# A change to a kernel

A Trainium2 kernel in Tile for eight cores. Each change is traced through the code before it is run; then its result is given, and at the end why.

## The inputs

From the reference program:

~~~python
kernel_name = 'mk_sandwich_d1_jaxref_r4_4ada02'
~~~

The reference program's inputs, by name, type and shape, before any split over the cores:

~~~text
L0_attn_x: bfloat16 [2, 2048, 256]
L0_attn_g: bfloat16 [1]
L0_attn_uv_w: bfloat16 [1152, 256]
L0_attn_gamma: bfloat16 [2, 128]
L0_attn_beta: bfloat16 [2, 128]
L0_attn_w_rel: bfloat16 [511]
L0_attn_o_w: bfloat16 [256, 512]
L0_attn_res_scale: bfloat16 [256]
L0_ffn_gate_weight: bfloat16 [32, 256]
L0_ffn_e_score_correction_bias: bfloat16 [32]
L0_ffn_experts_gate_up: bfloat16 [32, 256, 256]
L0_ffn_experts_down: bfloat16 [32, 256, 128]
L0_ffn_shared_gate_w: bfloat16 [256, 256]
L0_ffn_shared_up_w: bfloat16 [256, 256]
L0_ffn_shared_down_w: bfloat16 [256, 256]
~~~

## The kernel

This version passes the check below.

~~~python
import numpy as np
import ml_dtypes
from contextlib import ExitStack
from concourse import mybir, bass
from concourse.libnrt import PhysicalAddress, get_dma_mask_from_physical, logical_to_physical_core_id
BF = mybir.dt.bfloat16
F = mybir.dt.float32
AF = mybir.ActivationFunctionType
OP = mybir.AluOpType
AX = mybir.AxisListType
L, D, E, S, NE, I, T = 2048, 256, 512, 128, 32, 128, 512
P = 128
NEG = -1e30
CT = ((0,), (1,), (2,), (3,))
CN = (128, 128, 128, 128)
def input_shard_spec():
    return {"L0_attn_x": ("core_a", ("core_b", "hbm"), None)}
def _rope_table():
    half = S // 2
    freq = (10000.0 ** (np.arange(half) / half)).astype(np.float32)
    pos = np.arange(L, dtype=np.float32)
    ang = (pos[:, None] * freq[None]).astype(np.float32).astype(np.float64)
    c, s = np.cos(ang), np.sin(ang)
    t = np.concatenate([c, s], 1).reshape(4, 4, P, 128)
    return np.ascontiguousarray(t.transpose(0, 2, 1, 3)).reshape(4, P, 512).astype(ml_dtypes.bfloat16)
def _targets(arm):
    me = arm.logical % 4
    out = []
    for d in range(1, 4):
        dst = logical_to_physical_core_id(arm.logical - me + (me ^ d), arm.node_id_4, trn_type="TRN2")
        mask = get_dma_mask_from_physical(arm.pa.phys, dst)
        assert mask == 0xFFFF and dst // 8 == arm.pa.phys // 8
        out.append((dst, mask))
    return out
def kernel(tc, ins, outs):
    nc = tc.nc
    cs_d = nc.inline_tensor(_rope_table(), name="ropetab")
    eye = np.eye(P).astype(ml_dtypes.bfloat16)
    id_d = nc.inline_tensor(eye, name="eye")
    flag_d = nc.inline_tensor(np.repeat(np.array([[0.0], [0.0], [0.0], [1.0]] * 2, dtype=np.float32), P, 1), name="qflag")
    rev_d = nc.dram_tensor("wext", [1024], BF)
    comb_d = [nc.dram_tensor("combd%d" % i, [NE, n], BF) for i, n in enumerate(CN)]
    xb = ins["L0_attn_x"][0]
    uvw = ins["L0_attn_uv_w"]
    pid = nc.scalar.partition_id()
    quarter = nc.scalar.snap(pid % 4)
    def bcast1(ap, n):
        return ap.rearrange("(o a) -> o a", o=1).to_broadcast([P, n])
    with ExitStack() as es:
        cst = es.enter_context(tc.tile_pool(name="cst", bufs=1))
        work = es.enter_context(tc.tile_pool(name="work", bufs=2))
        work3 = es.enter_context(tc.tile_pool(name="work3", bufs=4))
        psA = es.enter_context(tc.tile_pool(name="psA", bufs=4, space=bass.MemoryType.PSUM))
        psB = es.enter_context(tc.tile_pool(name="psB", bufs=2, space=bass.MemoryType.PSUM))
        psC = es.enter_context(tc.tile_pool(name="psC", bufs=2, space=bass.MemoryType.PSUM))
        def bankA(dt=F):
            return psA.tile([P, 512 if dt == F else 1024], dt, name="bankA", tag="bankA")
        def bankB(dt=F):
            return psB.tile([P, 512 if dt == F else 1024], dt, name="bankB", tag="bankB")
        def bankC(dt=F):
            return psC.tile([P, 512 if dt == F else 1024], dt, name="bankC", tag="bankC")
        uvT = cst.tile([P, 2, 1152], BF, name="uvT")
        xo = cst.tile([P, 4, D], BF, name="xo")
        csq = cst.tile([P, 4, 128], BF, name="csq")
        ident = cst.tile([P, P], BF, name="ident")
        gb = cst.tile([P, 2, 2, S], BF, name="gb")
        gsc = cst.tile([P, 1], BF, name="gsc")
        w510 = cst.tile([P, 1], BF, name="w510")
        flg = cst.tile([P, 1], F, name="flg")
        rsc = cst.tile([P, D], BF, name="rsc")
        ebias = cst.tile([P, NE], BF, name="ebias")
        Tb = cst.tile([P, 4, 512], BF, name="Tb", tag="Tb")
        w8 = cst.tile([P, 8], BF, name="w8")
        xv = xb.rearrange("(t p) h -> p t h", p=P)
        nc.sync.dma_start(out=xo[:, 0:2, :], in_=xv[:, 0:2, :])
        nc.sync.dma_start(out=xo[:, 2:4, :], in_=xv[:, 2:4, :])
        nc.sync.dma_start_transpose(out=uvT[:, :, 512:1152], in_=uvw[512:1152, :])
        nc.sync.dma_start_transpose(out=uvT[:, :, 0:512], in_=uvw[0:512, :])
        nc.gpsimd.dma_start(out=gsc[:], in_=bcast1(ins["L0_attn_g"][:], 1))
        nc.gpsimd.dma_start(out=gb[:, 0], in_=ins["L0_attn_gamma"][:, :].rearrange("(o a) s -> o a s", o=1).to_broadcast([P, 2, S]))
        nc.gpsimd.dma_start(out=gb[:, 1], in_=ins["L0_attn_beta"][:, :].rearrange("(o a) s -> o a s", o=1).to_broadcast([P, 2, S]))
        nc.scalar.dma_start(out=ident[:], in_=id_d[:, :])
        nc.scalar.dma_start(out=w510[:], in_=bcast1(ins["L0_attn_w_rel"][510:511], 1))
        nc.scalar.dma_start(out=csq[:], in_=cs_d[bass.ds(quarter, 1), :, :].rearrange("o p (t s) -> p (o t) s", t=4))
        nc.scalar.dma_start(out=flg[:], in_=flag_d[bass.ds(pid, 1), :].rearrange("o p -> p o"))
        nc.sync.dma_start(out=rsc[:], in_=bcast1(ins["L0_attn_res_scale"][:], D))
        nc.sync.dma_start(out=ebias[:], in_=bcast1(ins["L0_ffn_e_score_correction_bias"][:], NE))
        owT = cst.tile([P, 4, D], BF, name="owT")
        gtT = cst.tile([P, 2, NE], BF, name="gtT")
        sgT = cst.tile([P, 2, 256], BF, name="sgT")
        suT = cst.tile([P, 2, 256], BF, name="suT")
        sdT = cst.tile([P, 2, 256], BF, name="sdT")
        guT = cst.tile([P, 2, 8192], BF, name="guT")
        dnT = cst.tile([P, 8192], BF, name="dnT")
        def late_loads():
            guf = ins["L0_ffn_experts_gate_up"][:, :, :].rearrange("e i h -> (e i) h")
            dnf = ins["L0_ffn_experts_down"][:, :, :].rearrange("e h i -> (e h) i")
            def gu(c):
                r = slice(c * 2048, (c + 1) * 2048)
                nc.sync.dma_start_transpose(out=guT[:, :, r], in_=guf[r, :])
            def dn(c):
                r = slice(c * 2048, (c + 1) * 2048)
                nc.sync.dma_start_transpose(out=dnT[:, r].rearrange("p (o f) -> p o f", o=1), in_=dnf[r, :])
            nc.sync.dma_start_transpose(out=owT[:], in_=ins["L0_attn_o_w"][:, :])
            nc.sync.dma_start_transpose(out=gtT[:], in_=ins["L0_ffn_gate_weight"][:, :])
            gu(0)
            nc.sync.dma_start_transpose(out=sgT[:], in_=ins["L0_ffn_shared_gate_w"][:, :])
            nc.sync.dma_start_transpose(out=suT[:], in_=ins["L0_ffn_shared_up_w"][:, :])
            gu(1)
            gu(2)
            nc.sync.dma_start_transpose(out=sdT[:], in_=ins["L0_ffn_shared_down_w"][:, :])
            gu(3)
            for c in range(4):
                dn(c)
        mhalf = cst.tile([P, 8], F, name="mhalf")
        ones = cst.tile([P, P], BF, name="ones")
        nc.vector.memset(ones[:], 1.0)
        isq = float(1.0 / np.sqrt(np.float32(S)))
        bk = cst.tile([P, 1], F, name="bk")
        wf = cst.tile([P, 1], F, name="wf")
        cnt = [0]
        def small(n):
            cnt[0] += 1
            return cst.tile([P, n], F, name="sm%d" % cnt[0])
        def stats(srcs):
            n = len(srcs)
            cnt[0] += 1
            mv = cst.tile([P, n, 2], F, name="mv%d" % cnt[0])
            st = work.tile([P, n, 6], F, name="bnst%d" % n)
            for k, s in enumerate(srcs):
                nc.vector.bn_stats(st[:, k, :], s)
            for k in range(n):
                nc.vector.bn_aggr(mv[:, k, :], st[:, k, :])
            return mv
        def rms_scale(var, n):
            a, b, r = small(n), small(n), small(n)
            nc.vector.tensor_scalar(a[:], var, scalar1=1e-5, scalar2=1e-10, op0=OP.add, op1=OP.mult)
            nc.vector.tensor_tensor(a[:], a[:], var, op=OP.max)
            nc.gpsimd.tensor_tensor(b[:], a[:], mhalf[:, 0:n], op=OP.pow)
            nc.vector.tensor_scalar(r[:], b[:], scalar1=gsc[:, 0:1], scalar2=None, op0=OP.mult)
            return r
        def ln_scale(var, n):
            a, r = small(n), small(n)
            nc.vector.tensor_scalar(a[:], var, scalar1=1e-5, scalar2=None, op0=OP.add)
            nc.gpsimd.tensor_tensor(r[:], a[:], mhalf[:, 0:n], op=OP.pow)
            return r
        def shift(mv, r, n):
            b = small(n)
            nc.vector.scalar_tensor_tensor(b[:], mv[:, :, 0], -1.0, r[:], op0=OP.mult, op1=OP.mult)
            return b
        def normed(out, src, r, b, k):
            nc.scalar.activation(out, src, AF.Identity, scale=r[:, k:k + 1], bias=b[:, k:k + 1])
        def weave(*lists):
            lists = [list(l) for l in lists]
            while any(lists):
                for l in lists:
                    if l:
                        l.pop(0)()
        def rope(m, cs_, a, n, r1):
            g_ = gb[:, 0, a:a + 1, :].to_broadcast([P, n, S])
            b_ = gb[:, 1, a:a + 1, :].to_broadcast([P, n, S])
            r2 = work.tile([P, n, S], BF, name="roper2%d" % n)
            c_ = cs_[:, :, 0:64].rearrange("p t (o s) -> p t o s", o=1).to_broadcast([P, n, 2, 64])
            s_ = cs_[:, :, 64:128].rearrange("p t (o s) -> p t o s", o=1).to_broadcast([P, n, 2, 64])
            r0 = work.tile([P, n, S], BF, name="roper0%d" % n)
            mv = r0[:].rearrange("p t (o s) -> p t o s", o=2)
            tt = nc.vector.tensor_tensor
            return [
                lambda: tt(r0[:], m[:], g_, op=OP.mult),
                lambda: tt(r0[:], r0[:], b_, op=OP.add),
                lambda: tt(r1[:].rearrange("p t (o s) -> p t o s", o=2), mv, c_, op=OP.mult),
                lambda: tt(r2[:].rearrange("p t (o s) -> p t o s", o=2), mv, s_, op=OP.mult),
                lambda: tt(r1[:, :, 0:64], r1[:, :, 0:64], r2[:, :, 64:128], op=OP.subtract),
                lambda: tt(r1[:, :, 64:128], r1[:, :, 64:128], r2[:, :, 0:64], op=OP.add),
            ]
        def flip(r1, out, n=4, act=False):
            pt = bankA(BF)
            for t in range(n):
                nc.tensor.transpose(pt[:, t * P:(t + 1) * P], r1[:, t, :], ident)
            if act:
                nc.scalar.copy(out, pt[:, 0:n * P])
            else:
                nc.vector.tensor_copy(out, pt[:, 0:n * P])
        kown = cst.tile([P, 512], BF, name="kown")
        krem = cst.tile([P, 3, 512], BF, name="krem")
        vown = cst.tile([P, 4, 512], BF, name="vown")
        vrem = cst.tile([P, 4, 4, 512], BF, name="vrem", tag="vrem")
        xc = cst.tile([P, 4, D], BF, name="xc")
        xcT = cst.tile([P, 4, 2, P], BF, name="xcT")
        xno = cst.tile([P, 4, D], BF, name="xno")
        xnoT = cst.tile([P, 2, T], BF, name="xnoT")
        qT = cst.tile([P, T], BF, name="qT")
        uT = cst.tile([P, 4, T], BF, name="uT")
        mvo = cst.tile([P, 4, 2], F, name="mvo")
        class Own:
            def __init__(self, t0, n):
                self.t0, self.n, self.sl = t0, n, slice(t0 * P, (t0 + n) * P)
            def centred(self):
                st = work.tile([P, self.n, 6], F, name="bno%d" % self.n)
                self.pt = bankA(BF)
                for t in range(self.n):
                    nc.vector.bn_stats(st[:, t, :], xo[:, t, :])
                for t in range(self.n):
                    nc.vector.bn_aggr(mvo[:, t, :], st[:, t, :])
            def shifted(self, t):
                nc.vector.tensor_scalar(xc[:, t, :], xo[:, t, :], scalar1=mvo[:, t, 0:1], scalar2=None, op0=OP.subtract)
                for h in range(2):
                    nc.tensor.transpose(self.pt[:, (2 * t + h) * P:(2 * t + h + 1) * P], xc[:, t, h * P:(h + 1) * P], ident)
            def lift(self, t, eng):
                (eng.copy if eng is nc.scalar else eng.tensor_copy)(xcT[:, t:t + 2, :, :].rearrange("p t h c -> p (t h c)"), self.pt[:, t * 256:(t + 2) * 256])
            def scale(self):
                n = self.n
                mv = mvo[:, self.t0:self.t0 + n, :]
                a, b, r = small(n), small(n), small(n)
                self.r = r
                def last():
                    nc.vector.tensor_tensor(a[:], a[:], mv[:, :, 1], op=OP.max)
                    nc.gpsimd.tensor_tensor(b[:], a[:], mhalf[:, 0:n], op=OP.pow)
                    nc.gpsimd.tensor_scalar(r[:], b[:], scalar1=gsc[:, 0:1], scalar2=None, op0=OP.mult)
                return [lambda: nc.vector.tensor_scalar(a[:], mv[:, :, 1], scalar1=1e-10, scalar2=1e-15, op0=OP.mult, op1=OP.add), last]
            def norm(self):
                def one(k):
                    t = self.t0 + k
                    nc.vector.tensor_scalar(xno[:, t, :], xo[:, t, :], scalar1=mvo[:, t, 0:1], scalar2=self.r[:, k:k + 1], op0=OP.subtract, op1=OP.mult)
                return [lambda k=k: one(k) for k in range(self.n)]
            def flipx(self):
                n = self.n
                pt = bankB(BF)
                for h in range(2):
                    for k in range(n):
                        nc.tensor.transpose(pt[:, (h * n + k) * P:(h * n + k + 1) * P], xno[:, self.t0 + k, h * P:(h + 1) * P], ident)
                nc.vector.tensor_copy(xnoT[:, :, self.sl], pt[:, 0:2 * n * P].rearrange("p (h t) -> p h t", h=2))
            def base(self):
                pq = bankA()
                n = self.n
                for k in range(n):
                    for h in range(2):
                        nc.tensor.matmul(pq[:, k * P:(k + 1) * P], xcT[:, k, h, :], uvT[:, h, 1024:1152], start=(h == 0), stop=(h == 1))
                self.b = cst.tile([P, n, S], BF, name="base")
                for k in range(n):
                    nc.scalar.activation(self.b[:, k, :], pq[:, k * P:(k + 1) * P], AF.Silu, scale=self.r[:, k:k + 1])
            def rope(self, a):
                r1 = cst.tile([P, self.n, S], BF, name="roped%d" % a)
                return r1, rope(self.b, csq, a, self.n, r1)
            def v(self, t):
                pv = bankB()
                for h in range(2):
                    nc.tensor.matmul(pv[:], xcT[:, t, h, :], uvT[:, h, 512:1024], start=(h == 0), stop=(h == 1))
                nc.scalar.activation(vown[:, t, :], pv[:], AF.Silu, scale=self.r[:, t:t + 1])
            def u(self):
                n = self.n * P
                m = 512 // n
                for e0 in range(0, 4, m):
                    pu = bankB()
                    for e in range(e0, e0 + m):
                        for h in range(2):
                            nc.tensor.matmul(pu[:, (e - e0) * n:(e - e0 + 1) * n], uvT[:, h, e * P:(e + 1) * P], xnoT[:, h, self.sl], start=(h == 0), stop=(h == 1))
                    nc.scalar.activation(uT[:, e0:e0 + m, self.sl], pu[:, 0:m * n].rearrange("p (e t) -> p e t", e=m), AF.Silu)
        xlr = cst.tile([P, 4, D], F, name="xlr")
        def residual(t0, n):
            lro = ln_scale(mvo[:, t0:t0 + n, 1], n)
            for k in range(n):
                t = t0 + k
                nc.gpsimd.tensor_scalar(xlr[:, t, :], xo[:, t, :], scalar1=mvo[:, t, 0:1], scalar2=lro[:, k:k + 1], op0=OP.subtract, op1=OP.mult)
                nc.gpsimd.tensor_tensor(xlr[:, t, :], xlr[:, t, :], rsc[:], op=OP.mult)
        class Attn:
            def __init__(self, ck):
                self.ck, self.n, self.i0 = ck, CN[ck], CT[ck][0] * P
                self.g = 512 // self.n
                self.units = (0, 1, 2, 3)
                self.av = None
                self.K = {}
            def scores(self, u):
                n, i0 = self.n, self.i0
                ps = bankC()
                b = self.units[u]
                for k in range(4):
                    o = ps[:, k * n:(k + 1) * n]
                    kk = krem[:, b - 1, k * P:(k + 1) * P] if b else kown[:, k * P:(k + 1) * P]
                    nc.tensor.matmul(o, kk, qT[:, i0:i0 + n], start=True, stop=(b != 3))
                    if b == 3:
                        hi = 511 - i0
                        lo = hi - n
                        nc.tensor.matmul(o, ident[:], Td[:, k, hi:(lo if lo >= 0 else None):-1], start=False, stop=True)
                r = work3.tile([P, 512], BF, name="rr")
                nc.scalar.activation(r[:], ps[:], AF.Relu, scale=isq, bias=bk[:, 0:1])
                K = work3.tile([P, 512], BF, name="KK")
                nc.vector.tensor_tensor(K[:], r[:], r[:], op=OP.mult)
                self.K[u] = K
            def values(self, u):
                n = self.n
                if self.av is None:
                    self.av = [bankA() for _ in range(n // P)]
                s = self.units[u]
                for k in range(4):
                    vv = vrem[:, s - 1, k, :] if s else vown[:, k, :]
                    first = u == 0 and k == 0
                    last = u == len(self.units) - 1 and k == self.g - 1
                    for e in range(4):
                        b, o = (e * n) // 512, (e * n) % 512
                        nc.tensor.matmul(self.av[b][:, o:o + n], vv[:, e * P:(e + 1) * P], self.K[u][:, k * n:(k + 1) * n],
                                         start=(first and o == 0), stop=(last and o + n == 512), skip_group_check=True)
            def finish(self):
                n, i0 = self.n, self.i0
                uo = cst.tile([P, 4, n], BF, name="uo%d" % self.ck)
                m = 512 // n
                for b in range(len(self.av)):
                    nc.vector.tensor_tensor(uo[:, m * b:m * (b + 1), :], self.av[b][:].rearrange("p (a i) -> p a i", a=m), uT[:, m * b:m * (b + 1), i0:i0 + n], op=OP.mult)
                return uo
        x1 = cst.tile([P, 4, D], F, name="x1")
        late = {}
        gms, mks = [], []
        for ck in range(len(CT)):
            gms.append(cst.tile([P, 12], F, name="gm%d" % ck))
            mks.append(cst.tile([P, NE + 2], F, name="mk%d" % ck))
        ebh = cst.tile([P, NE], F, name="ebh")
        def post(ck, uo, res):
            ts_ = CT[ck]
            t0, nt, n = ts_[0], len(ts_), CN[ck]
            po = bankB()
            for k in range(nt):
                for e in range(4):
                    nc.tensor.matmul(po[:, k * D:(k + 1) * D], uo[:, e, k * P:(k + 1) * P], owT[:, e, :], start=(e == 0), stop=(e == 3))
            y = work.tile([P, nt, D], F, name="y%d" % nt, tag="y")
            nc.vector.tensor_tensor(y[:], po[:, 0:nt * D].rearrange("p (t h) -> p t h", t=nt), xlr[:, t0:t0 + nt, :], op=OP.add)
            mv = stats([y[:, k, :] for k in range(nt)])
            ry = ln_scale(mv[:, :, 1], nt)
            yield
            z = work.tile([P, nt, D], F, name="z%d" % nt, tag="z")
            if ck:
                by = shift(mv, ry, nt)
            for k in range(nt):
                if ck:
                    normed(z[:, k, :], y[:, k, :], ry, by, k)
                else:
                    nc.vector.tensor_scalar(z[:, k, :], y[:, k, :], scalar1=mv[:, k, 0:1], scalar2=ry[:, k:k + 1], op0=OP.subtract, op1=OP.mult)
            nc.vector.tensor_tensor(x1[:, t0:t0 + nt, :], z[:], xo[:, t0:t0 + nt, :], op=OP.add)
            mv = stats([x1[:, t, :] for t in ts_])
            rz = ln_scale(mv[:, :, 1], nt)
            yield
            if ck:
                bz = shift(mv, rz, nt)
            x2 = work.tile([P, nt, D], F, name="x2%d" % nt, tag="x2")
            xh = work.tile([P, nt, D], BF, name="xh%d" % nt, tag="xh")
            xl = work.tile([P, nt, D], BF, name="xl%d" % nt, tag="xl")
            for k in range(nt):
                for o_ in (xh, x2):
                    if ck:
                        normed(o_[:, k, :], x1[:, t0 + k, :], rz, bz, k)
                    else:
                        nc.vector.tensor_scalar(o_[:, k, :], x1[:, t0 + k, :], scalar1=mv[:, k, 0:1], scalar2=rz[:, k:k + 1], op0=OP.subtract, op1=OP.mult)
            nc.vector.tensor_tensor(xl[:], x2[:], xh[:], op=OP.subtract)
            xhT = cst.tile([P, 2, n], BF, name="xhT%d" % ck)
            xlT = cst.tile([P, 2, n], BF, name="xlT%d" % ck)
            res["x"] = xhT
            yield
            pt = bankB(BF)
            for q, src in ((0, xh), (1, xl)):
                for h in range(2):
                    for k in range(nt):
                        o = (2 * q + h) * n + k * P
                        nc.tensor.transpose(pt[:, o:o + P], src[:, k, h * P:(h + 1) * P], ident)
            nc.scalar.copy(xhT[:].rearrange("p h t -> p (h t)"), pt[:, 0:2 * n])
            nc.scalar.copy(xlT[:].rearrange("p h t -> p (h t)"), pt[:, 2 * n:4 * n])
            yield
            lg = bankB()
            for k in range(nt):
                m = 0
                for src in (xhT, xlT):
                    for h in range(2):
                        nc.tensor.matmul(lg[:, k * NE:(k + 1) * NE], src[:, h, k * P:(k + 1) * P], gtT[:, h, :], start=(m == 0), stop=(m == 3))
                        m += 1
            th = work.tile([P, NE], F, name="th")
            nc.scalar.activation(th[:], lg[:, 0:NE], AF.Tanh, scale=0.5)
            sfc = work.tile([P, NE], F, name="sfc")
            nc.vector.scalar_tensor_tensor(sfc[:], th[:], 0.5, ebh[:], op0=OP.mult, op1=OP.add)
            gm, mk = gms[ck], mks[ck]
            sf4 = sfc[:].rearrange("p (g k) -> p g k", k=4)
            nc.vector.tensor_reduce(gm[:, 0:8], sf4, axis=AX.X, op=OP.max)
            g8 = work.tile([P, 8], F, name="g8")
            nc.vector.max(g8[:], gm[:, 0:8])
            nc.vector.memset(g8[:, 4:8], NEG)
            gr = work.tile([P, 12], F, name="gr")
            nc.vector.match_replace(gr[:], g8[:], gm[:], 1e30)
            nc.vector.scalar_tensor_tensor(mk[:, 0:NE].rearrange("p (g k) -> p g k", k=4),
                                           gr[:, 0:8].rearrange("p (g o) -> p g o", o=1).to_broadcast([P, 8, 4]), 1e29, sf4, op0=OP.is_ge, op1=OP.mult)
            e8 = work.tile([P, 8], F, name="e8")
            nc.vector.max(e8[:], mk[:, 0:NE])
            nc.vector.memset(e8[:, 6:8], NEG)
            er = work.tile([P, NE + 2], F, name="er")
            nc.vector.match_replace(er[:], e8[:], mk[:], 1e30)
            sco = work.tile([P, NE], F, name="sco")
            nc.vector.tensor_scalar(sco[:], th[:], scalar1=0.5, scalar2=0.5, op0=OP.mult, op1=OP.add)
            sm = work.tile([P, 1], F, name="sm")
            nc.vector.scalar_tensor_tensor(er[:, 0:NE], er[:, 0:NE], 1e29, sco[:], op0=OP.is_ge, op1=OP.mult, accum_out=sm[:])
            nc.vector.tensor_scalar(sm[:], sm[:], scalar1=1e-20, scalar2=0.4, op0=OP.add, op1=OP.mult)
            cb = work.tile([P, 1, NE], BF, name="cb")
            nc.vector.reciprocal(sm[:], sm[:])
            nc.vector.tensor_scalar(cb[:, 0, :], er[:, 0:NE], scalar1=sm[:, 0:1], scalar2=None, op0=OP.mult)
            yield
            pc = bankB(BF)
            for k in range(nt):
                nc.tensor.transpose(pc[0:NE, k * P:(k + 1) * P], cb[:, k, :], ident)
            combT = work.tile([NE, n], BF, name="combT%d" % nt, tag="combT")
            nc.vector.tensor_copy(combT[:], pc[0:NE, 0:n])
            nc.sync.dma_start(out=comb_d[ck][:, :], in_=combT[:])
            if ck < 2:
                Cb = cst.tile([P, NE, n], BF, name="Cb%d" % ck)
            else:
                if ck == 2:
                    late["Cb"] = cst.tile([P, 2, NE, n], BF, name="Cb23", tag="vrem")
                Cb = late["Cb"][:, ck - 2]
            for c in range(4):
                nc.sync.dma_start(out=Cb[:, c * 8:(c + 1) * 8, :], in_=comb_d[ck][c * 8:(c + 1) * 8, :].rearrange("(o e) t -> o e t", o=1).to_broadcast([P, 8, n]))
            res["C"] = Cb
            yield
        LAG = 15
        hpool = es.enter_context(tc.tile_pool(name="hpool", bufs=LAG + 2))
        class Moe:
            NU = (NE + 2) // 2
            def __init__(self, ck, res, on_dve):
                self.ck, self.res, self.on_dve = ck, res, on_dve
                self.acc = None
                self.h, self.pend = {}, []
            def gateup(self, u):
                x = self.res["x"]
                pg = bankA()
                for which in range(2):
                    for k in range(2):
                        m = u * 2 + k
                        o = which * 256 + k * P
                        for h in range(2):
                            if m < 2:
                                w = (sgT, suT)[which][:, h, m * P:(m + 1) * P]
                            else:
                                w = guT[:, h, (m - 2) * 256 + which * P:(m - 2) * 256 + (which + 1) * P]
                            nc.tensor.matmul(pg[:, o:o + P], w, x[:, h, :], start=(h == 0), stop=(h == 1))
                sg = work3.tile([P, 256], BF, name="sg")
                nc.scalar.activation(sg[:], pg[:, 0:256], AF.Silu)
                hT = self.h[u] = hpool.tile([P, 256], BF, name="hT")
                nc.vector.tensor_tensor(hT[:], pg[:, 256:512], sg[:], op=OP.mult)
                if u:
                    self.pend.append(u)
            def weigh(self):
                if "C" not in self.res:
                    return
                for u in self.pend:
                    eng = nc.vector if u in self.on_dve else nc.gpsimd
                    eng.tensor_tensor(self.h[u][:], self.h[u][:], self.res["C"][:, 2 * u - 2:2 * u, :].rearrange("p e t -> p (e t)"), op=OP.mult)
                self.pend = []
            def down(self, u):
                assert u not in self.pend
                if self.acc is None:
                    self.acc = bankC()
                for k in range(2):
                    m = u * 2 + k
                    dw = sdT[:, m, :] if m < 2 else dnT[:, (m - 2) * 256:(m - 1) * 256]
                    nc.tensor.matmul(self.acc[:, 0:D], self.h[u][:, k * P:(k + 1) * P], dw, start=(m == 0), stop=(m == NE + 1))
        outf = outs[0][:, :, :].rearrange("b l h -> (b l) h")
        GT = ((0, 1), (2,), (3,))
        yos = [cst.tile([P, len(t), D], BF, name="yo%d" % i) for i, t in enumerate(GT)]
        def tail(ck, acc):
            ts_ = CT[ck]
            t0, nt = ts_[0], len(ts_)
            a3 = acc[:, 0:nt * D].rearrange("p (t h) -> p t h", t=nt)
            mv = stats([a3[:, k, :] for k in range(nt)])
            rf = ln_scale(mv[:, :, 1], nt)
            yield
            z = work.tile([P, nt, D], F, name="z%d" % nt, tag="z")
            for k in range(nt):
                nc.vector.tensor_scalar(z[:, k, :], a3[:, k, :], scalar1=mv[:, k, 0:1], scalar2=rf[:, k:k + 1], op0=OP.subtract, op1=OP.mult)
            yo = yos[max(ck - 1, 0)][:, ck % 2 if ck < 2 else 0, :].rearrange("p (t h) -> p t h", t=1)
            nc.vector.tensor_tensor(yo, z[:], x1[:, t0:t0 + nt, :], op=OP.add)
            yield
        def gather(g):
            yo, nt, t0 = yos[g], len(GT[g]), GT[g][0]
            every = cst.tile([P, 8, nt * D], BF, name="every%d" % g, tag=("every0", "Tb", "Td")[g])
            with tc.collective(replica_groups=[list(range(8))], shared_outs=[every[:]], sems=1) as cc:
                (recv,) = cc.sems
                inc = cc.remote_dma_broadcast_einops(every[:], yo[:].rearrange("p t h -> p (t h)"), remote_sem=recv, repeat="R p f -> S p R f")
                cc.wait_inc(recv, inc, acquire=[every[:]])
            for t in range(nt):
                nc.sync.dma_start(out=outf.rearrange("(r q) h -> q r h", r=8)[(t0 + t) * P:(t0 + t + 1) * P, :, :], in_=every[:, :, t * D:(t + 1) * D])
        ET = mybir.EngineType
        A = [Attn(i) for i in range(4)]
        Td = cst.tile([P, 4, 512], BF, name="Td", tag="Td")
        FRONT = {ET.PE, ET.Activation, ET.DVE, ET.Pool}
        oo = Own(0, 4)
        with tc.manual_schedule(engines=FRONT | {ET.SP}):
            table = cst.tile([P, 1], BF, name="table")
            nc.scalar.activation(table[:], ones[:, 0:1], AF.Silu)
            G, V = nc.gpsimd, nc.vector
            G.memset(mhalf[:], -0.5)
            G.tensor_copy(w8[:], w510[:, 0:1].to_broadcast([P, 8]))
            G.tensor_scalar(bk[:], w510[:], scalar1=isq, scalar2=None, op0=OP.mult)
            G.tensor_copy(wf[:], w510[:])
            nc.sync.dma_start(out=rev_d[:].rearrange("(p a) -> p a", a=8), in_=w8[:])
            nc.sync.dma_start(out=rev_d[0:511], in_=ins["L0_attn_w_rel"][:])
            nc.sync.dma_start(out=Tb[:], in_=bass.AP(tensor=rev_d, offset=0, ap=[[1, P], [128, 4], [1, 512]]))
            oo.centred()
            oo.shifted(0)
            oo.shifted(1)
            weave(oo.scale())
            oo.lift(0, nc.scalar)
            oo.shifted(2)
            oo.shifted(3)
            oo.lift(2, nc.vector)
            oo.base()
            for t in range(4):
                oo.v(t)
            kr, ops = oo.rope(1)
            weave(ops)
            flip(kr, kown[:, :], act=True)
            qr, ops = oo.rope(0)
            weave(ops)
            flip(qr, qT[:, :])
            past = cst.tile([1, 1], BF, name="past")
            G.tensor_copy(past[:], uvT[0:1, 0, 0:1])
            G.tensor_copy(past[:], uvT[0:1, 0, 512:513])
            group = tc.collective(replica_groups=[list(range(8))], shared_outs=[krem[:], vrem[:]], sems=4)
            with group as cc:
                got, passed = cc.sems[0:3], cc.sems[3]
                n_passed = cc.remote_sem_update_broadcast(passed).ins.remote_sem_inc()
                parts = [(vown[:, 0:2, :], lambda d: vrem[:, d, 0:2, :]), (kown[:, :], lambda d: krem[:, d, :]), (vown[:, 2:4, :], lambda d: vrem[:, d, 2:4, :])]
                for arm in tc.SwitchCoreId([ET.Pool], n=512):
                    to = _targets(arm)
                    for src, dst in parts:
                        for d in (1, 2, 0):
                            core, mask = to[d]
                            pa = PhysicalAddress.from_phys(core)
                            cc.remote_dma(dst(d), src, remote_sem=got[d], pid=pa.pnc, routing_id=pa.rid, dma_engine_mask=mask)
                for d in range(3):
                    cc.wait_inc(got[d], 16 * len(parts), acquire=[krem[:, d, :], vrem[:, d, :, :]])
                cc.wait_inc(passed, n_passed, acquire=[krem[:]])
            late_loads()
            weave(oo.norm())
            residual(0, 2)
            for t_ in gms + mks:
                G.memset(t_[:], NEG)
            G.tensor_scalar(ebh[:], ebias[:], scalar1=0.5, scalar2=None, op0=OP.add)
            V.tensor_scalar(Td[:], Tb[:], scalar1=wf[:, 0:1], scalar2=flg[:, 0:1], op0=OP.subtract, op1=OP.mult)
            SQ = [(a, 0) for a in A] + [(a, 1) for a in A] + [(a, u) for a in A for u in (2, 3)]
            SQ[0][0].scores(0)
            SQ[1][0].scores(0)
            for k in range(4):
                SQ[k + 2][0].scores(SQ[k + 2][1])
                SQ[k][0].values(SQ[k][1])
            oo.flipx()
            residual(2, 2)
            oo.u()
        def adv(g, n=1):
            for _ in range(n):
                next(g, None)
        with tc.manual_schedule(engines={ET.PE, ET.Pool}):
            R = [{} for _ in CT]
            G = [None] * 4
            steps = {11: [0], 12: [0], 13: [0, 1], 14: [1], 15: [0, 1, 2]}
            for k in range(4, len(SQ)):
                a, u = SQ[k]
                if k + 2 < len(SQ):
                    SQ[k + 2][0].scores(SQ[k + 2][1])
                for p_ in steps.get(k, ()):
                    adv(G[p_])
                a.values(u)
                if u == 3:
                    G[a.ck] = post(a.ck, a.finish(), R[a.ck])
            on_dve = (range(1, 17, 3), (4, 9, 14), (4, 9, 14, 15, 16), (0, 1, 2, 3, 5, 7, 9, 11, 12, 13, 14, 15, 16))
            moes = [Moe(ck, R[ck], on_dve[ck]) for ck in range(4)]
            NU = Moe.NU
            steps = {0: [0], 1: [3, 1], 2: [2, 3], 3: [1], 4: [2], 6: [0], 8: [2, 3], 10: [1, 2], 14: [3], 16: [3], 18: [2], 24: [3]}
            tails, gathers = {}, {48: 0, 64: 1}
            d = 0
            for g in range(4 * NU + LAG):
                if g < 4 * NU:
                    moes[g // NU].gateup(g % NU)
                for p_ in steps.get(g, ()):
                    adv(G[p_])
                for m in moes:
                    m.weigh()
                if g in tails:
                    adv(tails[g])
                if g in gathers:
                    gather(gathers[g])
                while d < 4 * NU and d + max(6, LAG - d // 3) <= g:
                    moes[d // NU].down(d % NU)
                    d += 1
                    if d % NU == 0 and d < 4 * NU:
                        t = tail(d // NU - 1, moes[d // NU - 1].acc)
                        tails[g + 1] = tails[g + 5] = t
            t3 = tail(3, moes[3].acc)
            adv(t3, 3)
            gather(2)
~~~

## The check

Each version is built for the chip and then run in the instruction-level simulator with its race detector on. The run must end, and the outputs must be finite and agree with the reference within bounds. A version can fail by a data race, a semaphore race, a deadlock, NaN or inf, wrong values, a read of memory that it has not written, or a refusal by the build. The simulator fills memory that was never written with NaN and refuses most reads of bytes that still belong to an earlier tile. Tile gives a tile its slot at its first write; tiles of one tag take their slots in the order in which the code first writes them, while other ready work may be reordered; a deadlock over slots is found when the kernel is built.

## Change 1, to the kernel above

~~~diff
--- before.py
+++ after.py
@@ -197,7 +197,7 @@
                 self.t0, self.n, self.sl = t0, n, slice(t0 * P, (t0 + n) * P)
             def centred(self):
                 st = work.tile([P, self.n, 6], F, name="bno%d" % self.n)
-                self.pt = bankA(BF)
+                self.pt = [bankA(BF), bankA(BF)]
                 for t in range(self.n):
                     nc.vector.bn_stats(st[:, t, :], xo[:, t, :])
                 for t in range(self.n):
@@ -205,9 +205,9 @@
             def shifted(self, t):
                 nc.vector.tensor_scalar(xc[:, t, :], xo[:, t, :], scalar1=mvo[:, t, 0:1], scalar2=None, op0=OP.subtract)
                 for h in range(2):
-                    nc.tensor.transpose(self.pt[:, (2 * t + h) * P:(2 * t + h + 1) * P], xc[:, t, h * P:(h + 1) * P], ident)
+                    nc.tensor.transpose(self.pt[t // 2][:, (2 * (t % 2) + h) * P:(2 * (t % 2) + h + 1) * P], xc[:, t, h * P:(h + 1) * P], ident)
             def lift(self, t, eng):
-                (eng.copy if eng is nc.scalar else eng.tensor_copy)(xcT[:, t:t + 2, :, :].rearrange("p t h c -> p (t h c)"), self.pt[:, t * 256:(t + 2) * 256])
+                (eng.copy if eng is nc.scalar else eng.tensor_copy)(xcT[:, t:t + 2, :, :].rearrange("p t h c -> p (t h c)"), self.pt[t // 2][:, 0:512])
             def scale(self):
                 n = self.n
                 mv = mvo[:, self.t0:self.t0 + n, :]
@@ -496,7 +496,9 @@
             G.tensor_copy(wf[:], w510[:])
             nc.sync.dma_start(out=rev_d[:].rearrange("(p a) -> p a", a=8), in_=w8[:])
             nc.sync.dma_start(out=rev_d[0:511], in_=ins["L0_attn_w_rel"][:])
-            nc.sync.dma_start(out=Tb[:], in_=bass.AP(tensor=rev_d, offset=0, ap=[[1, P], [128, 4], [1, 512]]))
+            warm = bankC()
+            for _ in range(40):
+                nc.tensor.matmul(warm[:, 0:P], ones[:], ones[:], start=True, stop=True)
             oo.centred()
             oo.shifted(0)
             oo.shifted(1)
@@ -517,28 +519,37 @@
             past = cst.tile([1, 1], BF, name="past")
             G.tensor_copy(past[:], uvT[0:1, 0, 0:1])
             G.tensor_copy(past[:], uvT[0:1, 0, 512:513])
-            group = tc.collective(replica_groups=[list(range(8))], shared_outs=[krem[:], vrem[:]], sems=4)
+            group = tc.collective(replica_groups=[list(range(8))], shared_outs=[krem[:], vrem[:]], sems=5)
             with group as cc:
-                got, passed = cc.sems[0:3], cc.sems[3]
+                got, passed, sent = cc.sems[0:3], cc.sems[3], cc.sems[4]
                 n_passed = cc.remote_sem_update_broadcast(passed).ins.remote_sem_inc()
-                parts = [(vown[:, 0:2, :], lambda d: vrem[:, d, 0:2, :]), (kown[:, :], lambda d: krem[:, d, :]), (vown[:, 2:4, :], lambda d: vrem[:, d, 2:4, :])]
                 for arm in tc.SwitchCoreId([ET.Pool], n=512):
                     to = _targets(arm)
-                    for src, dst in parts:
-                        for d in (1, 2, 0):
-                            core, mask = to[d]
-                            pa = PhysicalAddress.from_phys(core)
-                            cc.remote_dma(dst(d), src, remote_sem=got[d], pid=pa.pnc, routing_id=pa.rid, dma_engine_mask=mask)
-                for d in range(3):
-                    cc.wait_inc(got[d], 16 * len(parts), acquire=[krem[:, d, :], vrem[:, d, :, :]])
+                    n_sent = [0]
+                    def send(d, dst, src, slot=None):
+                        core, mask = to[d]
+                        pa = PhysicalAddress.from_phys(core)
+                        cc.remote_dma(dst, src, remote_sem=got[d if slot is None else slot], local_sem=sent, pid=pa.pnc, routing_id=pa.rid, dma_engine_mask=mask)
+                        n_sent[0] += 16
+                    send(1, vrem[:, 1, 0:2, :], vown[:, 0:2, :])
+                    send(1, vrem[:, 1, 2:4, :], vown[:, 2:4, :])
+                    send(1, krem[:, 1, :], kown[:, :])
+                    send(0, vrem[:, 0, :, :], vown[:])
+                    send(0, krem[:, 0, :], kown[:, :])
+                    cc.wait_inc(got[1], 48, acquire=[krem[:, 1, :], vrem[:, 1, :, :]], block_collective=True)
+                    send(0, vrem[:, 2, :, :], vrem[:, 1, :, :], 2)
+                    send(0, krem[:, 2, :], krem[:, 1, :], 2)
+                for d in (0, 2):
+                    cc.wait_inc(got[d], 32, acquire=[krem[:, d, :], vrem[:, d, :, :]])
+                cc.wait_inc(sent, n_sent[0], acquire_for_writing=[vown[:], kown[:], vrem[:], krem[:]])
                 cc.wait_inc(passed, n_passed, acquire=[krem[:]])
+            G.dma_start(out=Tb[:], in_=bass.AP(tensor=rev_d, offset=0, ap=[[1, P], [128, 4], [1, 512]]))
             late_loads()
             weave(oo.norm())
             residual(0, 2)
             for t_ in gms + mks:
                 G.memset(t_[:], NEG)
             G.tensor_scalar(ebh[:], ebias[:], scalar1=0.5, scalar2=None, op0=OP.add)
-            V.tensor_scalar(Td[:], Tb[:], scalar1=wf[:, 0:1], scalar2=flg[:, 0:1], op0=OP.subtract, op1=OP.mult)
             SQ = [(a, 0) for a in A] + [(a, 1) for a in A] + [(a, u) for a in A for u in (2, 3)]
             SQ[0][0].scores(0)
             SQ[1][0].scores(0)
@@ -562,6 +573,8 @@
                 for p_ in steps.get(k, ()):
                     adv(G[p_])
                 a.values(u)
+                if k == 5:
+                    nc.vector.tensor_scalar(Td[:], Tb[:], scalar1=wf[:, 0:1], scalar2=flg[:, 0:1], op0=OP.subtract, op1=OP.mult)
                 if u == 3:
                     G[a.ck] = post(a.ck, a.finish(), R[a.ck])
             on_dve = (range(1, 17, 3), (4, 9, 14), (4, 9, 14, 15, 16), (0, 1, 2, 3, 5, 7, 9, 11, 12, 13, 14, 15, 16))
~~~

### Trace

**Step 1. The hunks in order.**
- `centred`: `self.pt` becomes a list of two bankA tiles (psA, 4 bufs).
- `shifted` and `lift`: index `pt[t // 2]`, with columns taken from `t % 2`.
- Front block: the SP load of `Tb` goes. `warm = bankC()` and 40 matmuls of `ones` by `ones` come in.
- Collective: `sems` goes from 4 to 5. Nine direct sends become five direct sends and two relayed ones. A wait sits inside each core arm, and a `sent` semaphore is added.
- `Tb` is loaded from the Pool queue after the collective.
- The DVE write of `Td` moves from the front block to `k == 5` of the second block.

**Step 2. Do the two transpose banks keep the layout?** For t=0, h=0,1 the columns are 0:128 and 128:256 of pt[0]; for t=1 they are 256:384 and 384:512. For t=3, pt[1] gets 256:384 and 384:512. `lift(0)` reads `pt[0][:, 0:512]` into xcT tiles 0 and 1, and `lift(2)` reads `pt[1][:, 0:512]` into tiles 2 and 3. The order (t, h, c) matches the rearrange. All 512 columns are written before each read: shifted(0) and (1) precede lift(0), and (2) and (3) precede lift(2). ScalarE may read pt[0] while TensorE writes pt[1], but these are separate banks.

**Step 3. Do the bankA slots still suffice?** First writes in order are pt[0], pt[1], pq of `base`, the flip of kr, the flip of qr, then four `av`. The first four fill the slots. The qr flip takes pt[0]'s slot, whose last reader is `lift(0)`, issued well before. The `av` tiles follow pt[1], pq, kr flip and qr flip, whose readers are lift(2), the Silu in `base`, and the two copies in `flip`. All stand earlier in the manual order, so no wait points forward. The PSUM total remains 4+2+2 banks.

**Step 4. The warm matmuls.** `ones` is BF [P, P], written by `nc.vector.memset(ones[:], 1.0)` before the block. The output is `warm[:, 0:P]`, fp32, 512 bytes in one bank. Each has start=True, so stale bits do not matter, and all come from one queue. Nobody reads `warm`. It takes one of two bankC slots, and the first `scores` tiles come much later on the same TensorE queue. Nothing here can stall.

**Step 5. Does the relay put the right data in slot 2?** `to[0]`, `to[1]`, `to[2]` are me^1, me^2, me^3. On core s, slot 1 holds the data of s^2. `send(0, vrem[:, 2, :, :], vrem[:, 1, :, :], 2)` goes to r = s^1, and s^2 = r^3. The reader uses `krem[:, b - 1, ...]`, so b=3 expects me^3 in slot 2. For core 3, slot 2 holds core 0, sent by core 2, which got it from core 0. `krem` goes the same way. The direct slots 0 and 1 come from me^1 and me^2. Shapes agree: [P,4,512] to [P,4,512] and [P,512] to [P,512].

**Step 6. Semaphore counts.** got[1] receives three sends from me^2 alone: 48, and the wait is 48. got[0] receives two from me^1: 32. got[2] receives two relays from me^1: 32. The loop `for d in (0, 2)` waits for 32 each. `sent` rises on seven sends: 7*16 = 112. `n_sent` is rebuilt per arm, so after the loop it holds the last arm's 112, equal in every arm. Could shared increments satisfy a wait early? The Trainium skill's page on DMA warns that two DMAs in flight on one semaphore can fill an intermediate count. Every wait here is at the full total of its semaphore, so no partial count is used. Relay increments go to got[2], never to got[0], although they come from the same peer.

**Step 7. Is the relay's read ordered after the arrival?** The wait on got[1] for 48 stands before the two relay sends on Pool, and it covers both vrem halves and krem slot 1. A DMA that reads what an earlier DMA writes is not ordered by issue, but here a completion wait separates them. Nothing later writes slot 1 until `Cb23` takes the `vrem` tag, and the wait on `sent` has passed by then. The neighbour's write into slot 2 is consumed only after got[2] reaches 32.

**Step 8. Can the waits form a cycle?** Core 0 waits for core 2's first three sends, and core 2 for core 0's. Both issue those three, and the two sends to d=0, before waiting. got[2] needs me^1 to pass its got[1] wait, which depends only on first-phase sends. The chain ends. How the builder treats a wait inside a core arm, and what `block_collective` and `local_sem` do, is not in the printed lines.

**Step 9. Transposes beside remote writes.** The Trainium skill's page on hangs warns of crossbar transposes in flight with remote writes. The two `past` copies read both parts of `uvT` before the group, so the early transposes have landed before this core sends. `late_loads()` is traced after the collective, with the got and `sent` waits between, so this core's arrivals and sends should be finished; the edge from that to SP is the builder's. The relay adds sends, and `sent` counts them.

**Step 10. The moved `Tb` load.** `rev_d` is written twice on SP, [0:1024] and then [0:511]. The Pool load reads offsets up to 127+384+511 = 1022, inside 1024. The access is on the same DRAM tensor, so Tile's dependency tracking orders it after both writes. It has no transpose, so the Pool queue is legal.

**Step 11. The moved `Td` write.** Who reads `Td` first? `scores` with b == 3, that is u = 3. SQ has indices 0-3 for u=0, 4-7 for u=1, 8 = (A0,2), 9 = (A0,3). Index 9 is scored at k=7 through `SQ[k + 2]`. At k=5 index 7 is scored, then `Td` is written. At k=6 index 8 is scored, u=2, without `Td`. So the write is traced two trips before the first read. In the second block DVE is scheduled freely, and PE waits through the tile dependency. Its inputs `Tb`, `wf` and `flg` are all written in the front or earlier. The `Tb` tag is next used by `every1` and the `Td` tag by `every2`, both in the gathers, far later. The operands are SBUF bf16 with fp32 [P,1] scalars, as before the move.

**Step 12. Weighing.** No definite fault was found. The riskiest new access is the relay's read of `vrem[:, 1]`, closed by `cc.wait_inc(got[1], 48, ...)`. What remains uncertain is the builder's handling of a wait within the core switch, where a hang, a race report or a refusal would be the likeliest failure. The forecast is a pass.

Verdict before the run: it passes the check (chance of passing: 79 in 100).

### Result

The version passed the check.

## Why change 1 passed

A near version read memory that it had not written, or went out of bounds:

~~~text
concourse.bass_interp.WorkerFailure: Worker process crashed during simulation: 1 (exit code 1), 2 (exit code 1), 3 (exit code 1), 4 (exit code 1), 5 (exit code 1), 6 (exit code 1), 7 (exit code 1), 8 (exit code 1)
Worker 1 raised RuntimeError: Attempt to read data for sbuf tensor Td_179 (id: 54) accessed memory that's uninitialized
(The other workers' errors are in this exception's `raised`, and on stderr.)
~~~

From that version to this one:

~~~diff
--- before.py
+++ after.py
@@ -574,5 +574,5 @@
                     adv(G[p_])
                 a.values(u)
-                if k == 7:
+                if k == 5:
                     nc.vector.tensor_scalar(Td[:], Tb[:], scalar1=wf[:, 0:1], scalar2=flg[:, 0:1], op0=OP.subtract, op1=OP.mult)
                 if u == 3:
~~~

The easiest place to break is the moved write of `Td`. `SQ` puts (A0, 2) at index 8 and (A0, 3) at index 9. Only u = 3 gives b == 3 and reads `Td`. Trip k calls `SQ[k + 2][0].scores(...)` at its top, so index 9 is scored in trip 7, before the `if k == ...` line of that trip. With `if k == 5:` the write is traced two trips earlier. Tile then orders the TensorE read after the DVE write, although DVE lies outside this block's manual engines.

The near version has `if k == 7:`. There the matmul with `Td[:, k, hi:...:-1]` is traced before any write of `Td`, so no dependency can reach back to it. The message names `Td_179` as uninitialized, and workers 1 to 8 all crashed, though only worker 1's error is printed. The deciding rule comes from the code order and the message.

The relay is the other risk. `block_collective=True` on the `got[1]` wait makes it a real Pool wait that holds this collective's later sends. Its count of 48 is the full total of three sends, so `vrem[:, 1]` and `krem[:, 1]` have landed before they are forwarded.

On a chip. No chip run of this version is shown, and a pass in the simulator leaves that open.

The trace in hindsight. Step 11 decided it: index 9 is scored at k=7 and the write at k=5 precedes it, as the near version's message confirms.

The waits on `got[0]`, `got[2]` and `sent` use the default form and hold no engine; the `got[1]` wait runs on Pool and holds this collective's own later sends, signals and waits.

Step 8 left the effect of `block_collective` open, so step 7's "a completion wait separates them" was stated without support, but it holds. The pass settles step 8's doubt about a wait inside an arm for the build and the simulator only. Recounted and right: 48, 32, 112 and 1022.

To carry over. When a tile's only write moves into a software-pipelined loop, find the first trip whose look-ahead call reads it and check that the write is traced before that call, not merely in the same trip.
